# A change to a kernel

A Trainium2 kernel in Tile. Each change is traced through the code before it is run; then its result is given, and at the end why.

## The inputs

The reference program's inputs, by name, type and shape:

~~~text
L0_attn_x: float32 [8, 1024, 512]
L0_attn_W_in: float32 [512, 2048]
L0_attn_conv_w: float32 [1024, 1, 4]
L0_attn_conv_b: float32 [1024]
L0_attn_W_x: float32 [1024, 33]
L0_attn_A_log: float32 [1024, 16]
L0_attn_D_param: float32 [1024]
L0_attn_dt_bias: float32 [1024]
L0_attn_W_out: float32 [1024, 512]
L0_ffn_w_gate: float32 [1408, 512]
L0_ffn_w_up: float32 [1408, 512]
L0_ffn_w_down: float32 [512, 1408]
~~~

## The kernel

This version passes the check below.

~~~python
from contextlib import ExitStack
import concourse.bass as bass
import concourse.tile as tile
from concourse import mybir
from concourse.masks import make_identity
from concourse._compat import with_exitstack
F32 = mybir.dt.float32
BF16 = mybir.dt.bfloat16
U32 = mybir.dt.uint32
AF = mybir.ActivationFunctionType
ALU = mybir.AluOpType
AX = mybir.AxisListType
PSUM = bass.MemoryType.PSUM
DRAM = bass.MemoryType.DRAM
P = 128
BLK = 16
EXPONENT = 0x7F800000
SIGN = 0x80000000
EPS = 1e-5
TINY = 1e-12
DOWN = 1.0 - 2.0**-23
ROUND = 1.5 * 2.0**22
T = 512
SG = 4
D4 = P // SG
NQ = P // D4
NG = 4
FB = 256
HIDDEN = 31
SPLIT = 10
QUIET = 8
def blocks(ap):
    return ap.rearrange("p (n b) -> p n b", b=BLK)
def spread(scale, n):
    return scale.unsqueeze(2).to_broadcast([P, n, BLK])
def quantize_weight(nc, pool, w, K, name):
    n = K // BLK
    wa = pool.tile([P, K], F32, tag="wa", name=f"wa_{name}")
    nc.scalar.activation(wa, w, AF.Abs)
    top = pool.tile([P, n], F32, tag="top", name=f"top_{name}")
    nc.vector.tensor_reduce(top, blocks(wa), AX.X, ALU.max)
    sc = pool.tile([P, n], F32, tag="sc", name=f"sc_{name}")
    nc.vector.tensor_scalar(sc, top, 1.0 / 6.0, None, ALU.mult)
    rem = pool.tile([P, n], F32, tag="rem", name=f"rem_{name}")
    nc.vector.scalar_tensor_tensor(rem, sc, -4.0, top, ALU.mult, ALU.add)
    nc.vector.scalar_tensor_tensor(rem, sc, -2.0, rem, ALU.mult, ALU.add)
    nc.vector.scalar_tensor_tensor(sc, rem, 1.0 / 6.0, sc, ALU.mult, ALU.add)
    nc.vector.tensor_scalar(sc, sc, TINY, None, ALU.max)
    lv = pool.tile([P, K], BF16, tag="lv", name=f"lv_{name}", bufs=1)
    for step, mid in enumerate((5.0, 3.5, 2.5, 1.75, 1.25, 0.75, 0.25)):
        over = lv
        if step:
            over = pool.tile([P, K], BF16, tag="over", name=f"over_{name}_{step}", bufs=1)
        nc.vector.scalar_tensor_tensor(
            blocks(over), spread(sc, n), mid, blocks(wa), ALU.mult, ALU.is_lt
        )
        if step in (1, 3):
            nc.vector.scalar_tensor_tensor(lv, lv, 2.0, over, ALU.mult, ALU.add)
        elif step:
            nc.vector.tensor_tensor(lv, lv, over, ALU.add)
    nc.vector.scalar_tensor_tensor(
        blocks(wa), blocks(lv), 0.5, spread(sc, n), ALU.mult, ALU.mult
    )
    nc.vector.scalar_tensor_tensor(
        w.bitcast(U32), w.bitcast(U32), SIGN, wa.bitcast(U32), ALU.bitwise_and, ALU.bitwise_or
    )
def quantize(nc, pool, x, K, name):
    n = K // BLK
    sc = pool.tile([P, n], F32, tag="qs", name=f"qs_{name}")
    nc.vector.tensor_reduce(sc, blocks(x), AX.X, ALU.max, apply_absolute_value=True)
    nc.vector.tensor_scalar(sc, sc, 1.0 / 6.0, TINY, ALU.mult, ALU.max)
    rs = pool.tile([P, n], F32, tag="qr", name=f"qr_{name}")
    nc.vector.reciprocal(rs, sc)
    nc.vector.tensor_scalar(rs, rs, DOWN, None, ALU.mult)
    v = pool.tile([P, K], F32, tag="qv", name=f"qv_{name}", bufs=1)
    nc.vector.tensor_tensor(blocks(v), blocks(x), spread(rs, n), ALU.mult)
    m = pool.tile([P, K], F32, tag="qm", name=f"qm_{name}", bufs=1)
    nc.vector.tensor_scalar(m.bitcast(U32), v.bitcast(U32), EXPONENT, None, ALU.bitwise_and)
    nc.vector.tensor_scalar(m, m, 1.0, ROUND, ALU.max, ALU.mult)
    nc.vector.tensor_tensor(v, v, m, ALU.add)
    nc.vector.tensor_tensor(v, v, m, ALU.subtract)
    nc.vector.tensor_tensor(blocks(v), blocks(v), spread(sc, n), ALU.mult)
    return v
class Net:
    def __init__(self, tc, ctx, x, W_in, conv_w, conv_b, W_x, A_log, D_param, dt_bias, W_out,
                 w_gate, w_up, w_down, out):
        self.tc, self.nc = tc, tc.nc
        nc = self.nc
        B, L, self.DM = x.shape
        self.x = x.rearrange("b l h -> (b l) h")
        self.out = out.rearrange("b l h -> (b l) h")
        self.DI, self.DS = A_log.shape
        self.FF = w_gate.shape[0]
        self.KM, self.J, self.KF = self.DM // P, self.DI // P, self.FF // P
        self.NS = 2 * self.DS + 1
        self.H0 = conv_w.shape[2] - 1
        self.steps = L // T
        self.n = B * L // T
        self.TT = T // P
        J, DS, DM = self.J, self.DS, self.DM
        dram = ctx.enter_context(tc.tile_pool(name="scratch", bufs=1, space=DRAM))
        self.dpool = ctx.enter_context(tc.tile_pool(name="md", bufs=2, space=DRAM))
        cpool = ctx.enter_context(tc.tile_pool(name="mc", bufs=1))
        self.pool = ctx.enter_context(tc.tile_pool(name="mp", bufs=2))
        self.p_a = ctx.enter_context(tc.tile_pool(name="p_a", bufs=2, space=PSUM))
        self.p_y = ctx.enter_context(tc.tile_pool(name="p_y", bufs=1, space=PSUM))
        self.p_mm = ctx.enter_context(tc.tile_pool(name="p_mm", bufs=3, space=PSUM))
        def scratch(name, shape):
            return dram.tile(shape, F32, tag=name, name=name)
        n = range(self.n)
        self.xnT_d = [scratch(f"xnT{c}", [P, self.KM, T]) for c in n]
        self.xqT_d = [scratch(f"xqT{c}", [P, self.KM, T]) for c in n]
        self.hT_d = [scratch(f"hT{c}", [P, self.KF, T]) for c in n]
        self.r_d = [scratch(f"rd{t}", [P, DM]) for t in range(self.n * self.TT)]
        self.r_seen = set()
        self.pieces = [(f, min(FB, self.FF - f)) for f in range(0, self.FF, FB)]
        self.gu_d = [
            scratch(f"gu{i}", [P, 2, self.KM, w]) for i, (_, w) in enumerate(self.pieces)
        ]
        self.dT_d = scratch("dT", [P, self.KF, DM])
        self.weights_of = (w_gate, w_up, w_down)
        ident = cpool.tile([P, P], F32, tag="ident", name="ident")
        make_identity(nc, ident)
        self.ident = ident
        self.eps = cpool.tile([P, 1], F32, tag="eps", name="eps")
        nc.vector.memset(self.eps, EPS)
        self.Wx = cpool.tile([P, J, self.NS], F32, tag="Wx", name="Wx")
        nc.scalar.dma_start(self.Wx, W_x.rearrange("(j p) n -> p j n", p=P))
        self.Wout = cpool.tile([P, J, DM], F32, tag="Wout", name="Wout")
        nc.scalar.dma_start(self.Wout, W_out.rearrange("(j p) m -> p j m", p=P))
        self.cw = cpool.tile([P, J, self.H0 + 1], F32, tag="cw", name="cw")
        nc.scalar.dma_start(self.cw, conv_w.rearrange("(j p) o c -> p j (o c)", p=P))
        vecs = []
        for name, v in (("cb", conv_b), ("dtb", dt_bias), ("Dp", D_param)):
            vt = cpool.tile([P, J], F32, tag=name, name=name)
            nc.scalar.dma_start(vt, v.rearrange("(j p) -> p j", p=P))
            vecs.append(vt)
        self.cb, self.dtb, Dp = vecs
        self.A = cpool.tile([P, J * NQ, NG], F32, tag="A", name="A")
        self.state = cpool.tile([P, J * NQ, NG], F32, tag="state", name="state")
        A_all = self.pool.tile([P, J * NQ, DS], F32, tag="z", name="A_all", bufs=1)
        for s in range(SG):
            rows = slice(s * D4, (s + 1) * D4)
            nc.scalar.dma_start(A_all[rows], A_log.rearrange("(g d) n -> d g n", d=D4))
            nc.scalar.activation(
                self.A[rows],
                A_all[rows].rearrange("d g (q s) -> d g q s", s=SG)[:, :, :, s],
                AF.Exp,
            )
        nc.vector.tensor_scalar(self.A, self.A, -1.0, None, ALU.mult)
        self.summed = cpool.tile([P, D4], F32, tag="summed", name="summed")
        nc.vector.tensor_tensor(self.summed, ident[:, :D4], ident[:, D4 : 2 * D4], ALU.add)
        for s in range(2, SG):
            nc.vector.tensor_tensor(
                self.summed, self.summed, ident[:, s * D4 : (s + 1) * D4], ALU.add
            )
        self.Dd = cpool.tile([P, J, P], F32, tag="Dd", name="Dd")
        for j in range(J):
            nc.vector.tensor_scalar(self.Dd[:, j, :], ident, Dp[:, j : j + 1], None, ALU.mult)
        self.Win_v = W_in.rearrange("(k p) n -> p k n", p=P)
    def transposed(self, pp, src, n, name):
        nc = self.nc
        st = pp.tile([P, 8, P], F32, tag="st", name=f"st_{name}")
        for k0 in range(0, n, 4):
            kn = min(4, n - k0)
            pt = self.p_mm.tile([P, 4, P], F32, tag="mm", name=f"pt_{name}_{k0}")
            for k in range(kn):
                nc.tensor.transpose(pt[:, k, :], src[:, (k0 + k) * P : (k0 + k + 1) * P], self.ident)
            nc.scalar.copy(st[:, k0 : k0 + kn, :], pt[:, :kn, :])
        return st
    def prepare_gate_up(self, pp, g, r0):
        nc = self.nc
        w = self.weights_of[g]
        rn = min(2, self.KF - r0)
        wt = pp.tile([P, 2, self.DM], F32, tag="wt", name=f"wt_{g}_{r0}")
        nc.sync.dma_start(
            wt[:, :rn, :], w[r0 * P : (r0 + rn) * P, :].rearrange("(r p) k -> p r k", p=P)
        )
        flat = wt[:, :rn, :].rearrange("p r k -> p (r k)")
        quantize_weight(nc, pp, flat, rn * self.DM, f"{g}_{r0}")
        st = self.transposed(pp, flat, rn * self.KM, f"{g}_{r0}")
        for r in range(rn):
            f, o = divmod((r0 + r) * P, FB)
            nc.sync.dma_start(
                self.gu_d[f][:, g, :, o : o + P], st[:, r * self.KM : (r + 1) * self.KM, :]
            )
    def prepare_down(self, pp, r, k0):
        nc = self.nc
        kn = min(8, self.KF - k0)
        wt = pp.tile([P, 2 * self.DM], F32, tag="wt", name=f"wt_d_{r}_{k0}")
        nc.sync.dma_start(
            wt[:, : kn * P], self.weights_of[2][r * P : (r + 1) * P, k0 * P : (k0 + kn) * P]
        )
        quantize_weight(nc, pp, wt[:, : kn * P], kn * P, f"d_{r}_{k0}")
        st = self.transposed(pp, wt, kn, f"d_{r}_{k0}")
        nc.sync.dma_start(self.dT_d[:, k0 : k0 + kn, r * P : (r + 1) * P], st[:, :kn, :])
    def normalize(self, pp, c, half):
        nc = self.nc
        G = self.TT // 2
        H = self.DM
        name = f"{c}_{half}"
        t0 = c * T + half * G * P
        xg = pp.tile([P, G, H], F32, tag="wt", name=f"xg_{name}")
        nc.sync.dma_start(xg, self.x[t0 : t0 + G * P, :].rearrange("(i p) h -> p i h", p=P))
        stats = pp.tile([P, G, 6], F32, tag="stat", name=f"stat_{name}")
        mv = pp.tile([P, G, 2], F32, tag="mv", name=f"mv_{name}")
        for i in range(G):
            nc.vector.bn_stats(stats[:, i, :], xg[:, i, :])
            nc.vector.bn_aggr(mv[:, i, :], stats[:, i, :])
        var = mv[:, :, 1]
        rstd = pp.tile([P, G], F32, tag="rstd", name=f"rstd_{name}")
        nc.scalar.activation(rstd, var, AF.Sqrt, bias=self.eps)
        nc.vector.reciprocal(rstd, rstd)
        err = pp.tile([P, G], F32, tag="err", name=f"err_{name}")
        nc.vector.tensor_tensor(err, rstd, rstd, ALU.mult)
        nc.vector.scalar_tensor_tensor(err, var, EPS, err, ALU.add, ALU.mult)
        nc.vector.tensor_scalar(err, err, -0.5, 1.5, ALU.mult, ALU.add)
        nc.vector.tensor_tensor(rstd, rstd, err, ALU.mult)
        xn = pp.tile([P, G, H], F32, tag="wa", name=f"xn_{name}")
        for i in range(G):
            nc.vector.tensor_scalar(
                xn[:, i, :], xg[:, i, :], mv[:, i, 0:1], rstd[:, i : i + 1],
                ALU.subtract, ALU.mult,
            )
        flat = xn.rearrange("p i h -> p (i h)")
        xq = quantize(nc, pp, flat, G * H, f"x{name}")
        for src, dst in ((flat, self.xnT_d), (xq, self.xqT_d)):
            st = self.transposed(pp, src, G * self.KM, f"{dst[c].name}_{half}")
            for i in range(G):
                o = (half * G + i) * P
                nc.sync.dma_start(
                    dst[c][:, :, o : o + P], st[:, i * self.KM : (i + 1) * self.KM, :]
                )
    def begin(self, c):
        nc = self.nc
        s = Step()
        s.c, s.first, s.last = c, c % self.steps == 0, c % self.steps == self.steps - 1
        H0 = self.H0
        s.xT = self.pool.tile([P, self.KM, H0 + T], F32, tag="xT", name=f"xT_{c}", bufs=1)
        if s.first:
            nc.gpsimd.memset(s.xT[:, :, :H0], 0.0)
        else:
            nc.sync.dma_start(s.xT[:, :, :H0], self.xnT_d[c - 1][:, :, T - H0 :])
        nc.sync.dma_start(s.xT[:, :, H0:], self.xnT_d[c])
        s.xc = self.pool.tile([P, self.J, T], F32, tag="xc", name=f"xc_{c}", bufs=1)
        s.z, s.xz_d, s.dd_d, s.reps = {}, [None] * self.J, [None] * self.J, [None] * self.J
        return s
    def weights(self, s, j, off, name):
        w = self.pool.tile([P, self.KM, P], F32, tag="w", name=f"w{name}_{s.c}_{j}")
        self.nc.sync.dma_start(w, self.Win_v[:, :, off + j * P : off + (j + 1) * P])
        return w
    def project_x(self, s, j):
        nc, c, H0 = self.nc, s.c, self.H0
        TH = T // 2
        w = self.weights(s, j, 0, "x")
        for i in range(2):
            px = self.p_mm.tile([P, T], F32, tag="mm", name=f"px_{c}_{j}_{i}")
            for k in range(self.KM):
                nc.tensor.matmul(
                    px[:, : H0 + TH], w[:, k, :], s.xT[:, k, i * TH : i * TH + H0 + TH],
                    start=(k == 0), stop=(k == self.KM - 1),
                )
            ca = s.xc[:, j, i * TH : (i + 1) * TH]
            nc.scalar.activation(
                ca, px[:, H0 : H0 + TH], AF.Identity,
                bias=self.cb[:, j : j + 1], scale=self.cw[:, j, H0 : H0 + 1],
            )
            for k in range(H0):
                nc.vector.scalar_tensor_tensor(
                    ca, px[:, k : k + TH], self.cw[:, j, k : k + 1], ca, ALU.mult, ALU.add
                )
            yield
    def project_z(self, s, j):
        nc, c = self.nc, s.c
        w = self.weights(s, j, self.DI, "z")
        h, i = divmod(j, 2)
        if i == 0:
            s.z[h] = self.pool.tile([P, 2, T], F32, tag="z", name=f"z_{c}_{h}", bufs=1)
        pz = self.p_mm.tile([P, T], F32, tag="mm", name=f"pz_{c}_{j}")
        for k in range(self.KM):
            nc.tensor.matmul(
                pz, w[:, k, :], s.xT[:, k, self.H0 :], start=(k == 0), stop=(k == self.KM - 1)
            )
        nc.scalar.copy(s.z[h][:, i, :], pz)
    def silus(self, s, h):
        nc = self.nc
        xs = s.xc[:, 2 * h : 2 * h + 2, :]
        nc.scalar.activation(xs, xs, AF.Silu)
        nc.scalar.activation(s.z[h], s.z[h], AF.Silu)
        for i, j in enumerate((2 * h, 2 * h + 1)):
            d = self.dpool.tile([P, 2, T], F32, tag=f"xz{j}", name=f"xz_{s.c}_{j}")
            nc.sync.dma_start(d[:, 0, :], s.xc[:, j, :])
            nc.sync.dma_start(d[:, 1, :], s.z[h][:, i, :])
            s.xz_d[j] = d
    def parameters(self, s):
        nc, c = self.nc, s.c
        ps = self.p_mm.tile([P, T], F32, tag="mm", name=f"ps_{c}")
        for j in range(self.J):
            nc.tensor.matmul(
                ps[: self.NS, :], self.Wx[:, j, :], s.xc[:, j, :],
                start=(j == 0), stop=(j == self.J - 1),
            )
            if j == 3:
                yield
        ssm = self.pool.tile([P, T], F32, tag="row", name=f"ssm_{c}", bufs=1)
        nc.scalar.copy(ssm[: self.NS, :], ps[: self.NS, :])
        s.ssm_d = self.dpool.tile([self.NS, T], F32, tag="ssm_d", name=f"ssm_d_{c}")
        nc.sync.dma_start(s.ssm_d, ssm[: self.NS, :])
        s.row = self.pool.tile([P, T], F32, tag="row", name=f"row_{c}", bufs=1)
        nc.sync.dma_start(
            s.row, s.ssm_d[2 * self.DS : self.NS, :].to_broadcast([P, T])
        )
        s.B, s.C = [None] * NG, [None] * NG
    def fetch_bc(self, s, q):
        for name, list_, r0 in (("B", s.B, 0), ("C", s.C, self.DS)):
            t = self.pool.tile([P, T], F32, tag=f"{name}{q}", name=f"{name}{q}_{s.c}", bufs=1)
            for i in range(SG):
                r = r0 + q * SG + i
                self.nc.sync.dma_start(
                    t[i * D4 : (i + 1) * D4, :], s.ssm_d[r : r + 1, :].to_broadcast([D4, T])
                )
            list_[q] = t
    def steps_of(self, s, h):
        nc, c = self.nc, s.c
        for j in (2 * h, 2 * h + 1):
            dd = self.pool.tile([P, 2, T], F32, tag="dd", name=f"dd_{c}_{j}")
            nc.scalar.activation(dd[:, 0, :], s.row, AF.Softplus, bias=self.dtb[:, j : j + 1])
            nc.gpsimd.tensor_tensor(dd[:, 1, :], dd[:, 0, :], s.xc[:, j, :], ALU.mult)
            d = self.dpool.tile([P, 2, T], F32, tag=f"ddd{j}", name=f"ddd_{c}_{j}")
            nc.sync.dma_start(d, dd)
            s.dd_d[j] = d
    def fetch(self, s, j):
        r = self.pool.tile([P, NQ, 2, T], F32, tag="rep", name=f"rep_{s.c}_{j}")
        for n in range(SG):
            self.nc.sync.dma_start(
                r[n * D4 : (n + 1) * D4], s.dd_d[j].rearrange("(g d) o t -> d g o t", d=D4)
            )
        s.reps[j] = r
    def ahead(self, s):
        for h in range(self.J // 2):
            for j in (2 * h, 2 * h + 1):
                yield from self.project_x(s, j)
                self.project_z(s, j)
                yield
            self.silus(s, h)
            yield
        yield from self.parameters(s)
        yield
        for h in range(0, self.J // 2, 2):
            self.steps_of(s, h)
            self.steps_of(s, h + 1)
            yield
        self.fetch(s, 0)
        yield
    def scan(self, s, j, q, py, pieces):
        nc, c = self.nc, s.c
        rep = s.reps[j]
        hcs = []
        for h in range(0, NQ, 2):
            ah = self.p_a.tile([P, 2, T], F32, tag="ah", name=f"ah_{c}_{j}_{q}_{h}")
            g = j * NQ + h
            for i in range(2):
                nc.scalar.activation(
                    ah[:, i, :], rep[:, h + i, 0, :], AF.Exp,
                    scale=self.A[:, g + i, q : q + 1],
                )
            u = self.pool.tile([P, 2, T], F32, tag="u", name=f"u_{c}_{j}_{q}_{h}")
            nc.gpsimd.tensor_tensor(
                u, rep[:, h : h + 2, 1, :], s.B[q].unsqueeze(1).to_broadcast([P, 2, T]), ALU.mult
            )
            for i in range(2):
                nc.vector.tensor_tensor_scan(
                    ah[:, i, :], ah[:, i, :], u[:, i, :],
                    0.0 if s.first else self.state[:, g + i, q : q + 1],
                    ALU.mult, ALU.add,
                )
            if not s.last:
                nc.vector.tensor_copy(self.state[:, g : g + 2, q], ah[:, :, T - 1])
            hc = self.pool.tile([P, 2, T], F32, tag="hc", name=f"hc_{c}_{j}_{q}_{h}", bufs=3)
            nc.vector.tensor_tensor(
                hc, ah, s.C[q].unsqueeze(1).to_broadcast([P, 2, T]), ALU.mult
            )
            hcs.append(hc)
            if h == 0:
                next(pieces)
        if q == 0:
            py.append(self.p_y.tile([P, T], F32, tag="py", name=f"py_{c}_{j}"))
            xz = self.pool.tile([P, 2, T], F32, tag="xz", name=f"xzr_{c}_{j}")
            nc.sync.dma_start(xz, s.xz_d[j])
            py.append(xz)
            nc.tensor.matmul(py[0], self.Dd[:, j, :], xz[:, 0, :], start=True, stop=False)
        for i in range(NQ):
            nc.tensor.matmul(
                py[0][i * D4 : (i + 1) * D4, :], self.summed, hcs[i // 2][:, i % 2, :],
                start=False, stop=(q == NG - 1),
            )
        next(pieces)
    def gate(self, s, j, py):
        if j == 0:
            s.y = self.pool.tile([P, self.J, T], F32, tag="y", name=f"y_{s.c}", bufs=1)
        self.nc.vector.tensor_tensor(s.y[:, j, :], py[0], py[1][:, 1, :], ALU.mult)
    def add(self, t, po):
        nc = self.nc
        tok = slice(t * P, (t + 1) * P)
        r = self.pool.tile([P, self.DM], F32, tag="r", name=f"r_{t}_{t in self.r_seen}")
        nc.sync.dma_start(r, self.r_d[t] if t in self.r_seen else self.x[tok, :])
        nc.vector.tensor_tensor(r, r, po, ALU.add)
        nc.sync.dma_start(self.out[tok, :] if t in self.r_seen else self.r_d[t], r)
        self.r_seen.add(t)
    def finish(self, s):
        nc = self.nc
        for i in range(self.TT):
            t = s.c * self.TT + i
            po = self.p_mm.tile([P, self.DM], F32, tag="mm", name=f"po_{t}")
            for j in range(self.J):
                nc.tensor.matmul(
                    po, s.y[:, j, i * P : (i + 1) * P], self.Wout[:, j, :],
                    start=(j == 0), stop=(j == self.J - 1),
                )
                if j == 3:
                    yield
            self.add(t, po)
            yield
    def gate_up(self, fp, c):
        nc = self.nc
        xq = fp.tile([P, self.KM, T], F32, tag="xq", name=f"xq_{c}", bufs=1)
        nc.sync.dma_start(xq, self.xqT_d[c])
        last = None
        def load(n):
            w = fp.tile([P, 2, self.KM, self.pieces[n][1]], F32, tag="gu", name=f"gu_{c}_{n}")
            nc.sync.dma_start(w, self.gu_d[n])
            return w
        def matmuls(n, w, g, pair):
            width = self.pieces[n][1]
            pm = self.p_mm.tile([P, 2, width], F32, tag="mm", name=f"p{'gu'[g]}_{c}_{n}_{pair}")
            for i in range(2):
                t = (2 * pair + i) * P
                for k in range(self.KM):
                    nc.tensor.matmul(
                        pm[:, i, :], xq[:, k, t : t + P], w[:, g, k, :],
                        start=(k == 0), stop=(k == self.KM - 1),
                    )
            return pm
        def quant(n, h):
            K = self.TT * self.pieces[n][1]
            return n, quantize(nc, fp, h.rearrange("p i f -> p (i f)"), K, f"h{c}_{n}")
        def put(n, hq):
            width = self.pieces[n][1]
            hv = hq.rearrange("p (i f) -> p i f", f=width)
            st = fp.tile([P, FB // P, T], F32, tag="hT", name=f"hT_{c}_{n}", bufs=1)
            for b in range(width // P):
                pt = self.p_mm.tile([P, T], F32, tag="mm", name=f"pth_{c}_{n}_{b}")
                for i in range(self.TT):
                    nc.tensor.transpose(
                        pt[:, i * P : (i + 1) * P], hv[:, i, b * P : (b + 1) * P], self.ident
                    )
                nc.scalar.copy(st[:, b, :], pt)
            k0 = self.pieces[n][0] // P
            nc.sync.dma_start(
                self.hT_d[c][:, k0 : k0 + width // P, :], st[:, : width // P, :]
            )
        w = load(0)
        for n in range(len(self.pieces)):
            width = self.pieces[n][1]
            nxt = load(n + 1) if n + 1 < len(self.pieces) else None
            pg = [matmuls(n, w, 0, 0)]
            yield
            pg.append(matmuls(n, w, 0, 1))
            yield
            h = fp.tile([P, self.TT, width], F32, tag="h", name=f"h_{c}_{n}")
            for pair in range(2):
                nc.scalar.activation(h[:, 2 * pair : 2 * pair + 2, :], pg[pair], AF.Silu)
            if last is not None:
                last = quant(*last)
            pu = [matmuls(n, w, 1, 0)]
            yield
            nc.vector.tensor_tensor(h[:, :2, :], h[:, :2, :], pu[0], ALU.mult)
            pu.append(matmuls(n, w, 1, 1))
            yield
            nc.vector.tensor_tensor(h[:, 2:, :], h[:, 2:, :], pu[1], ALU.mult)
            if last is not None:
                put(*last)
                yield
            last, w = (n, h), nxt
        last = quant(*last)
        yield
        put(*last)
        yield
    def down(self, fp, dT, t):
        nc = self.nc
        c, i = divmod(t, self.TT)
        h = fp.tile([P, self.KF, P], F32, tag="hTr", name=f"hTr_{t}")
        nc.sync.dma_start(h, self.hT_d[c][:, :, i * P : (i + 1) * P])
        po = self.p_mm.tile([P, self.DM], F32, tag="mm", name=f"pod_{t}")
        for k in range(self.KF):
            nc.tensor.matmul(
                po, h[:, k, :], dT[:, k, :], start=(k == 0), stop=(k == self.KF - 1)
            )
            if k in (3, 7):
                yield
        self.add(t, po)
        yield
    def run(self):
        tc, nc, n = self.tc, self.nc, self.n
        KF = self.KF
        with tc.tile_pool(name="prep", bufs=2) as pp:
            for half in range(2):
                self.normalize(pp, 0, half)
            s = self.begin(0)
            first = self.ahead(s)
            work = [lambda g=g, r=r: self.prepare_gate_up(pp, g, r)
                    for r in range(0, KF, 2) for g in range(2)]
            work += [lambda r=r, k=k: self.prepare_down(pp, r, k)
                     for r in range(self.KM) for k in range(0, KF, 8)]
            work += [lambda c=c, h=h: self.normalize(pp, c, h)
                     for c in range(1, n) for h in range(2)]
            for w in work:
                w()
                next(first, None)
            for _ in first:
                pass
            for q in range(NG):
                self.fetch_bc(s, q)
        with ExitStack() as ffn:
            fp = ffn.enter_context(tc.tile_pool(name="ff", bufs=2))
            hidden = (p for c in range(n) for p in self.gate_up(fp, c))
            s, done = self.sweep(s, None, range(SPLIT), hidden, n * HIDDEN)
        with ExitStack() as ffn:
            fp = ffn.enter_context(tc.tile_pool(name="fd", bufs=2))
            dT = fp.tile([P, KF, self.DM], F32, tag="dT", name="dT", bufs=1)
            nc.sync.dma_start(dT, self.dT_d)
            order = [*range(SPLIT, n), *range(SPLIT)]
            downs = (
                p for c in order for i in range(self.TT)
                for p in self.down(fp, dT, c * self.TT + i)
            )
            s, done = self.sweep(s, done, range(SPLIT, n), downs, n * self.TT * 3)
        self.pending.pop()()
        for _ in self.finish(done):
            pass
    def sweep(self, s, done, chunks, others, count):
        per = 2 * NG * self.J
        free = len(chunks) * (per - QUIET)
        made = slots = 0
        def slot_work(pieces_of):
            nonlocal made, slots
            ends, nexts, n_next = pieces_of
            k = put = 0
            while True:
                if self.pending:
                    self.pending.pop()()
                if k < QUIET:
                    next(ends, None)
                else:
                    slots += 1
                    while put < n_next * (k - QUIET + 1) / (per - QUIET - 6):
                        put += 1
                        next(nexts, None)
                    while made < count * slots / free:
                        made += 1
                        next(others, None)
                if k == per - 1:
                    for it in (ends, nexts):
                        for _ in it:
                            pass
                k += 1
                yield
        for c in chunks:
            nxt = self.begin(c + 1) if c + 1 < self.n else None
            pieces = slot_work((
                self.finish(done) if done is not None else iter(()),
                self.ahead(nxt) if nxt is not None else iter(()),
                33,
            ))
            for j in range(self.J):
                py = []
                if j + 1 < self.J:
                    self.fetch(s, j + 1)
                for q in range(NG):
                    self.scan(s, j, q, py, pieces)
                    if j == self.J - 1 and nxt is not None:
                        self.fetch_bc(nxt, q)
                self.pending.append(lambda s=s, j=j, py=py: self.gate(s, j, py))
            done, s = s, nxt
        for _ in others:
            pass
        return s, done
    pending: list = []
class Step:
    pass
@with_exitstack
def mamba_ffn_kernel(
    ctx: ExitStack,
    tc: tile.TileContext,
    x: bass.AP,
    W_in: bass.AP,
    conv_w: bass.AP,
    conv_b: bass.AP,
    W_x: bass.AP,
    A_log: bass.AP,
    D_param: bass.AP,
    dt_bias: bass.AP,
    W_out: bass.AP,
    w_gate: bass.AP,
    w_up: bass.AP,
    w_down: bass.AP,
    out: bass.AP,
):
    Net(
        tc, ctx, x, W_in, conv_w, conv_b, W_x, A_log, D_param, dt_bias, W_out, w_gate, w_up,
        w_down, out,
    ).run()
_INS = [
    "L0_attn_x", "L0_attn_W_in", "L0_attn_conv_w", "L0_attn_conv_b", "L0_attn_W_x",
    "L0_attn_A_log", "L0_attn_D_param", "L0_attn_dt_bias", "L0_attn_W_out",
    "L0_ffn_w_gate", "L0_ffn_w_up", "L0_ffn_w_down",
]
def kernel(**inputs):
    import numpy as _np
    import concourse.bacc as _bacc
    import concourse.tile as _tile
    from concourse import mybir as _mybir
    from concourse.bass_utils import run_bass_kernel_spmd as _run
    nc = _bacc.Bacc("TRN2", target_bir_lowering=False, num_devices=1)
    arrays, args = {}, []
    for name in _INS:
        a = _np.ascontiguousarray(inputs[name])
        arrays[f"in_{name}_dram"] = a
        args.append(
            nc.dram_tensor(
                f"in_{name}_dram", a.shape, _mybir.dt.from_np(a.dtype), kind="ExternalInput"
            ).ap()
        )
    args.append(
        nc.dram_tensor(
            "out_0_dram", inputs["L0_attn_x"].shape, _mybir.dt.float32, kind="ExternalOutput"
        ).ap()
    )
    with _tile.TileContext(nc) as tc:
        mamba_ffn_kernel(tc, *args)
    r = _run(nc, [arrays], core_ids=[0])
    return r.results[0]["out_0_dram"]
~~~

## The check

Each version is built for the chip and then run in the instruction-level simulator with its race detector on. The run must end, and the outputs must be finite and agree with the reference within bounds. A version can fail by a data race, a semaphore race, a deadlock, NaN or inf, wrong values, a read of memory that it has not written, or a refusal by the build. The simulator fills memory that was never written with NaN and refuses most reads of bytes that still belong to an earlier tile. Tile gives a tile its slot at its first write; tiles of one tag take their slots in the order in which the code first writes them, while other ready work may be reordered; a deadlock over slots is found when the kernel is built.

## Change 1, to the kernel above

~~~diff
--- before.py
+++ after.py
@@ -1,3 +1,4 @@
+import math
 from contextlib import ExitStack
 import concourse.bass as bass
 import concourse.tile as tile
@@ -14,21 +15,22 @@
 DRAM = bass.MemoryType.DRAM
 P = 128
 BLK = 16
-EXPONENT = 0x7F800000
 SIGN = 0x80000000
 EPS = 1e-5
 TINY = 1e-12
 DOWN = 1.0 - 2.0**-23
-ROUND = 1.5 * 2.0**22
+STEEP = 0.47 * math.log(2.0)
+LEAST = math.log(1.05 * 2.0**22)
 T = 512
 SG = 4
 D4 = P // SG
 NQ = P // D4
 NG = 4
 FB = 256
-HIDDEN = 31
+HIDDEN = 37
 SPLIT = 10
-QUIET = 8
+LATE = 1
+QUIET = LATE + 8
 def blocks(ap):
     return ap.rearrange("p (n b) -> p n b", b=BLK)
 def spread(scale, n):
@@ -64,7 +66,12 @@
     nc.vector.scalar_tensor_tensor(
         w.bitcast(U32), w.bitcast(U32), SIGN, wa.bitcast(U32), ALU.bitwise_and, ALU.bitwise_or
     )
-def quantize(nc, pool, x, K, name):
+def step_of(nc, pool, v, K, steep, name):
+    m = pool.tile([P, K], BF16, tag="qm", name=f"qm_{name}", bufs=1)
+    nc.scalar.activation(m, v, AF.Abs)
+    nc.scalar.activation(m, m, AF.Exp, bias=steep, scale=STEEP)
+    return m
+def quantize(nc, pool, x, K, steep, name):
     n = K // BLK
     sc = pool.tile([P, n], F32, tag="qs", name=f"qs_{name}")
     nc.vector.tensor_reduce(sc, blocks(x), AX.X, ALU.max, apply_absolute_value=True)
@@ -74,9 +81,7 @@
     nc.vector.tensor_scalar(rs, rs, DOWN, None, ALU.mult)
     v = pool.tile([P, K], F32, tag="qv", name=f"qv_{name}", bufs=1)
     nc.vector.tensor_tensor(blocks(v), blocks(x), spread(rs, n), ALU.mult)
-    m = pool.tile([P, K], F32, tag="qm", name=f"qm_{name}", bufs=1)
-    nc.vector.tensor_scalar(m.bitcast(U32), v.bitcast(U32), EXPONENT, None, ALU.bitwise_and)
-    nc.vector.tensor_scalar(m, m, 1.0, ROUND, ALU.max, ALU.mult)
+    m = step_of(nc, pool, v, K, steep, name)
     nc.vector.tensor_tensor(v, v, m, ALU.add)
     nc.vector.tensor_tensor(v, v, m, ALU.subtract)
     nc.vector.tensor_tensor(blocks(v), blocks(v), spread(sc, n), ALU.mult)
@@ -124,6 +129,8 @@
         self.ident = ident
         self.eps = cpool.tile([P, 1], F32, tag="eps", name="eps")
         nc.vector.memset(self.eps, EPS)
+        self.steep = cpool.tile([P, 1], F32, tag="steep", name="steep")
+        nc.vector.memset(self.steep, LEAST)
         self.Wx = cpool.tile([P, J, self.NS], F32, tag="Wx", name="Wx")
         nc.scalar.dma_start(self.Wx, W_x.rearrange("(j p) n -> p j n", p=P))
         self.Wout = cpool.tile([P, J, DM], F32, tag="Wout", name="Wout")
@@ -223,7 +230,7 @@
                 ALU.subtract, ALU.mult,
             )
         flat = xn.rearrange("p i h -> p (i h)")
-        xq = quantize(nc, pp, flat, G * H, f"x{name}")
+        xq = quantize(nc, pp, flat, G * H, self.steep, f"x{name}")
         for src, dst in ((flat, self.xnT_d), (xq, self.xqT_d)):
             st = self.transposed(pp, src, G * self.KM, f"{dst[c].name}_{half}")
             for i in range(G):
@@ -352,7 +359,7 @@
             yield
         self.fetch(s, 0)
         yield
-    def scan(self, s, j, q, py, pieces):
+    def scan(self, s, j, q, pieces):
         nc, c = self.nc, s.c
         rep = s.reps[j]
         hcs = []
@@ -364,7 +371,7 @@
                     ah[:, i, :], rep[:, h + i, 0, :], AF.Exp,
                     scale=self.A[:, g + i, q : q + 1],
                 )
-            u = self.pool.tile([P, 2, T], F32, tag="u", name=f"u_{c}_{j}_{q}_{h}")
+            u = self.pool.tile([P, 2, T], F32, tag="u", name=f"u_{c}_{j}_{q}_{h}", bufs=3)
             nc.gpsimd.tensor_tensor(
                 u, rep[:, h : h + 2, 1, :], s.B[q].unsqueeze(1).to_broadcast([P, 2, T]), ALU.mult
             )
@@ -376,29 +383,43 @@
                 )
             if not s.last:
                 nc.vector.tensor_copy(self.state[:, g : g + 2, q], ah[:, :, T - 1])
-            hc = self.pool.tile([P, 2, T], F32, tag="hc", name=f"hc_{c}_{j}_{q}_{h}", bufs=3)
+            hc = self.pool.tile([P, 2, T], F32, tag="hc", name=f"hc_{c}_{j}_{q}_{h}", bufs=4)
             nc.vector.tensor_tensor(
                 hc, ah, s.C[q].unsqueeze(1).to_broadcast([P, 2, T]), ALU.mult
             )
             hcs.append(hc)
-            if h == 0:
-                next(pieces)
+            for later in [self.later.pop(0) for _ in list(self.later)]:
+                later()
+            if h:
+                self.later.append(lambda: self.sum_states(s, j, q, hcs))
+            next(pieces)
+    def sum_states(self, s, j, q, hcs):
+        nc, c = self.nc, s.c
         if q == 0:
-            py.append(self.p_y.tile([P, T], F32, tag="py", name=f"py_{c}_{j}"))
-            xz = self.pool.tile([P, 2, T], F32, tag="xz", name=f"xzr_{c}_{j}")
-            nc.sync.dma_start(xz, s.xz_d[j])
-            py.append(xz)
-            nc.tensor.matmul(py[0], self.Dd[:, j, :], xz[:, 0, :], start=True, stop=False)
+            s.py = self.p_y.tile([P, T], F32, tag="py", name=f"py_{c}_{j}")
+            nc.tensor.matmul(s.py, self.Dd[:, j, :], s.xcr, start=True, stop=False)
         for i in range(NQ):
             nc.tensor.matmul(
-                py[0][i * D4 : (i + 1) * D4, :], self.summed, hcs[i // 2][:, i % 2, :],
+                s.py[i * D4 : (i + 1) * D4, :], self.summed, hcs[i // 2][:, i % 2, :],
                 start=False, stop=(q == NG - 1),
             )
-        next(pieces)
-    def gate(self, s, j, py):
+        if q == 0:
+            self.fetch_x(s, j + 1)
+        if q == NG - 1:
+            self.later.append(lambda: self.gate(s, j))
+    def fetch_x(self, s, j):
+        if j < self.J:
+            s.xcr = self.pool.tile([P, T], F32, tag="xcr", name=f"xcr_{s.c}_{j}", bufs=1)
+            self.nc.sync.dma_start(s.xcr, s.xz_d[j][:, 0, :])
+    def fetch_z(self, s, j):
+        if j < self.J:
+            s.zr = self.pool.tile([P, T], F32, tag="zr", name=f"zr_{s.c}_{j}", bufs=1)
+            self.nc.sync.dma_start(s.zr, s.xz_d[j][:, 1, :])
+    def gate(self, s, j):
         if j == 0:
             s.y = self.pool.tile([P, self.J, T], F32, tag="y", name=f"y_{s.c}", bufs=1)
-        self.nc.vector.tensor_tensor(s.y[:, j, :], py[0], py[1][:, 1, :], ALU.mult)
+        self.nc.vector.tensor_tensor(s.y[:, j, :], s.py, s.zr, ALU.mult)
+        self.fetch_z(s, j + 1)
     def add(self, t, po):
         nc = self.nc
         tok = slice(t * P, (t + 1) * P)
@@ -426,9 +447,11 @@
         xq = fp.tile([P, self.KM, T], F32, tag="xq", name=f"xq_{c}", bufs=1)
         nc.sync.dma_start(xq, self.xqT_d[c])
         last = None
-        def load(n):
-            w = fp.tile([P, 2, self.KM, self.pieces[n][1]], F32, tag="gu", name=f"gu_{c}_{n}")
-            nc.sync.dma_start(w, self.gu_d[n])
+        def load(n, g):
+            w = fp.tile(
+                [P, self.KM, self.pieces[n][1]], F32, tag="gu", name=f"w{'gu'[g]}_{c}_{n}", bufs=3
+            )
+            nc.sync.dma_start(w, self.gu_d[n][:, g])
             return w
         def matmuls(n, w, g, pair):
             width = self.pieces[n][1]
@@ -437,13 +460,39 @@
                 t = (2 * pair + i) * P
                 for k in range(self.KM):
                     nc.tensor.matmul(
-                        pm[:, i, :], xq[:, k, t : t + P], w[:, g, k, :],
+                        pm[:, i, :], xq[:, k, t : t + P], w[:, k, :],
                         start=(k == 0), stop=(k == self.KM - 1),
                     )
             return pm
-        def quant(n, h):
+        def scales(n, h):
+            blk = self.TT * self.pieces[n][1] // BLK
+            flat = h.rearrange("p i f -> p (i f)")
+            pm = self.p_mm.tile([P, 2, blk], F32, tag="mm", name=f"ptop_{c}_{n}")
+            nc.vector.tensor_reduce(
+                pm[:, 0, :], blocks(flat), AX.X, ALU.max, apply_absolute_value=True
+            )
+            nc.vector.tensor_scalar(pm[:, 1, :], pm[:, 0, :], 1.0 / 6.0, TINY, ALU.mult, ALU.max)
+            sc = fp.tile([P, blk], F32, tag="sc", name=f"sc_{c}_{n}")
+            nc.vector.tensor_copy(sc, pm[:, 1, :])
+            nc.vector.reciprocal(pm[:, 0, :], pm[:, 1, :])
+            rs = fp.tile([P, blk], F32, tag="rs", name=f"rs_{c}_{n}")
+            nc.vector.tensor_scalar(rs, pm[:, 0, :], DOWN, None, ALU.mult)
+            return n, flat, sc, rs
+        def rounding(n, flat, sc, rs):
             K = self.TT * self.pieces[n][1]
-            return n, quantize(nc, fp, h.rearrange("p i f -> p (i f)"), K, f"h{c}_{n}")
+            v = fp.tile([P, K], F32, tag="qv", name=f"qv_{c}_{n}")
+            nc.gpsimd.tensor_tensor(blocks(v), blocks(flat), spread(rs, K // BLK), ALU.mult)
+            yield
+            m = step_of(nc, fp, v, K, self.steep, f"{c}_{n}")
+            yield
+            nc.gpsimd.tensor_tensor(v, v, m, ALU.add)
+            yield
+            nc.gpsimd.tensor_tensor(v, v, m, ALU.subtract)
+            yield
+            nc.gpsimd.tensor_tensor(blocks(v), blocks(v), spread(sc, K // BLK), ALU.mult)
+            yield
+            yield
+            put(n, v)
         def put(n, hq):
             width = self.pieces[n][1]
             hv = hq.rearrange("p (i f) -> p i f", f=width)
@@ -459,33 +508,40 @@
             nc.sync.dma_start(
                 self.hT_d[c][:, k0 : k0 + width // P, :], st[:, : width // P, :]
             )
-        w = load(0)
+        rounding_now = []
+        def advance():
+            for r in list(rounding_now):
+                if next(r, True):
+                    rounding_now.remove(r)
+        wg = load(0, 0)
         for n in range(len(self.pieces)):
             width = self.pieces[n][1]
-            nxt = load(n + 1) if n + 1 < len(self.pieces) else None
-            pg = [matmuls(n, w, 0, 0)]
-            yield
-            pg.append(matmuls(n, w, 0, 1))
-            yield
-            h = fp.tile([P, self.TT, width], F32, tag="h", name=f"h_{c}_{n}")
+            wu = load(n, 1)
+            advance()
+            pg = [matmuls(n, wg, 0, 0)]
+            yield
+            advance()
+            pg.append(matmuls(n, wg, 0, 1))
+            if n + 1 < len(self.pieces):
+                wg = load(n + 1, 0)
+            yield
+            advance()
+            h = fp.tile([P, self.TT, width], F32, tag="h", name=f"h_{c}_{n}", bufs=1)
             for pair in range(2):
                 nc.scalar.activation(h[:, 2 * pair : 2 * pair + 2, :], pg[pair], AF.Silu)
-            if last is not None:
-                last = quant(*last)
-            pu = [matmuls(n, w, 1, 0)]
-            yield
+            pu = [matmuls(n, wu, 1, 0)]
+            yield
+            advance()
             nc.vector.tensor_tensor(h[:, :2, :], h[:, :2, :], pu[0], ALU.mult)
-            pu.append(matmuls(n, w, 1, 1))
-            yield
+            pu.append(matmuls(n, wu, 1, 1))
+            yield
+            advance()
             nc.vector.tensor_tensor(h[:, 2:, :], h[:, 2:, :], pu[1], ALU.mult)
-            if last is not None:
-                put(*last)
-                yield
-            last, w = (n, h), nxt
-        last = quant(*last)
-        yield
-        put(*last)
-        yield
+            rounding_now.append(rounding(*scales(n, h)))
+            yield
+        while rounding_now:
+            advance()
+            yield
     def down(self, fp, dT, t):
         nc = self.nc
         c, i = divmod(t, self.TT)
@@ -503,6 +559,7 @@
     def run(self):
         tc, nc, n = self.tc, self.nc, self.n
         KF = self.KF
+        order = {mybir.EngineType.PE}
         with tc.tile_pool(name="prep", bufs=2) as pp:
             for half in range(2):
                 self.normalize(pp, 0, half)
@@ -524,18 +581,21 @@
         with ExitStack() as ffn:
             fp = ffn.enter_context(tc.tile_pool(name="ff", bufs=2))
             hidden = (p for c in range(n) for p in self.gate_up(fp, c))
-            s, done = self.sweep(s, None, range(SPLIT), hidden, n * HIDDEN)
+            with tc.manual_schedule(engines=order):
+                s, done = self.sweep(s, None, range(SPLIT), hidden, n * HIDDEN)
         with ExitStack() as ffn:
             fp = ffn.enter_context(tc.tile_pool(name="fd", bufs=2))
             dT = fp.tile([P, KF, self.DM], F32, tag="dT", name="dT", bufs=1)
             nc.sync.dma_start(dT, self.dT_d)
-            order = [*range(SPLIT, n), *range(SPLIT)]
+            steps = [*range(SPLIT, n), *range(SPLIT)]
             downs = (
-                p for c in order for i in range(self.TT)
+                p for c in steps for i in range(self.TT)
                 for p in self.down(fp, dT, c * self.TT + i)
             )
-            s, done = self.sweep(s, done, range(SPLIT, n), downs, n * self.TT * 3)
-        self.pending.pop()()
+            with tc.manual_schedule(engines=order):
+                s, done = self.sweep(s, done, range(SPLIT, n), downs, n * self.TT * 3)
+        while self.later:
+            self.later.pop(0)()
         for _ in self.finish(done):
             pass
     def sweep(self, s, done, chunks, others, count):
@@ -547,10 +607,12 @@
             ends, nexts, n_next = pieces_of
             k = put = 0
             while True:
-                if self.pending:
-                    self.pending.pop()()
+                if k == LATE:
+                    self.fetch_x(s, 0)
+                    self.fetch_z(s, 0)
                 if k < QUIET:
-                    next(ends, None)
+                    if k >= LATE:
+                        next(ends, None)
                 else:
                     slots += 1
                     while put < n_next * (k - QUIET + 1) / (per - QUIET - 6):
@@ -573,19 +635,17 @@
                 33,
             ))
             for j in range(self.J):
-                py = []
                 if j + 1 < self.J:
                     self.fetch(s, j + 1)
                 for q in range(NG):
-                    self.scan(s, j, q, py, pieces)
+                    self.scan(s, j, q, pieces)
                     if j == self.J - 1 and nxt is not None:
                         self.fetch_bc(nxt, q)
-                self.pending.append(lambda s=s, j=j, py=py: self.gate(s, j, py))
             done, s = s, nxt
         for _ in others:
             pass
         return s, done
-    pending: list = []
+    later: list = []
 class Step:
     pass
 @with_exitstack
~~~

### Trace

1. The hunks, in order.
   - Constants: `STEEP`, `LEAST`, `HIDDEN = 37`, `LATE = 1`, `QUIET = 9`.
   - `step_of`: a BF16 `qm` from two ScalarE activations replaces the exponent mask in `quantize`.
   - New constant tile `steep`.
   - `scan`: `u` gets 3 slots and `hc` 4. The matmuls move to `sum_states`, queued on `self.later`. `xz` splits into `xcr` and `zr`, one slot each, and `gate` is queued.
   - `gate_up`: `gu` is loaded per matrix with 3 slots. `scales` works in a PSUM `mm` tile, and `rounding` is a generator on GpSimd.
   - `run`/`sweep`: `manual_schedule` on PE, `order` renamed to `steps`, fetches at `k == LATE`, the pending list replaced.

2. Arithmetic of `step_of`. Is the rounding step still right? m = 1.05·2^22·2^(0.47|v|).
   - At v=0, m is about 1.047·2^22 in BF16, so v+m has a spacing of 0.5.
   - m reaches 2^23 at |v| = log2(1.90476)/0.47 = 1.978. Any threshold from 1.75 to 2.25 gives the same result, since both steps round to 2 there.
   - m reaches 2^24 at |v| = 1.9296/0.47 = 4.106, inside 3.5 to 4.5, where both steps give 4.
   - At 6, 1.05·2^2.82 = 7.41, below 8, so the spacing stays 2.
   - BF16 rounding of |v| moves a threshold by about 0.01 to 0.02, and rounding of m by about the same. The Trainium skill (ScalarE activation LUTs) gives exp errors of some 165 ULP, which is negligible.
   - m is a multiple of 2^15, so ties go to even as with the old constant. If m lands exactly on 2^23 and v is negative, the finer step 0.5 still gives -2.
   
   Values hold.

3. Operands of `step_of`. `bias=steep` is a `[P, 1]` tile written by `nc.vector.memset(self.steep, LEAST)` in the constructor, before any `normalize`. The float32 `v` plus BF16 `m` into float32 is an ordinary mixed input. In place `nc.scalar.activation(m, m, AF.Exp, ...)` is elementwise. Closed.

4. Slot count. J=8 follows from the passing values: NG=4 gives per=64, and 33 pieces of `ahead` are 8·3+4+1+1+2+1. With QUIET=9, `put < 33*(k-8)/49` reaches 33 at k=57. `fetch_bc(nxt, 0)` comes after scan (j=7,q=0), whose slots are 56 and 57, so `ssm_d` and `s.B` exist. `finish` has 4·2=8 pieces and `ends` is called at k=1..8, which is eight calls. Closed.

5. Order of `later`. Chunk 0:
   - scan(0,0): h=0 runs nothing, then k=0. h=2 queues `sum_states(0,0)`, then k=1 runs `fetch_x(s,0)` and `fetch_z(s,0)`.
   - scan(0,1) h=0 runs `sum_states(0,0)`, which reads `s.xcr`, already assigned; it then calls `fetch_x(s,1)`.
   - Middle: `sum_states(0,3)` at scan(1,0) h=0 queues the gate. The gate runs at h=2, reads `s.py` and `s.zr`, then calls `fetch_z(s,1)`. `s.py` is replaced only at scan(1,1) h=0.
   - Chunk boundary: scan(c,0,0) h=0 runs the old chunk's last sum, h=2 its last gate. Then k=1 starts `finish(done)`, after all of `y` is written.
   - Is the new `y` (one slot) written before `finish` has read the old one? `finish`'s last piece is k=8, reached in scan(1,0) h=0. `gate(s,0)` runs in that scan's h=2, later. Closed.
   - End: `while self.later` runs the sum, then the gate it appended, then `finish`.
   
   The lambda captures arguments of its own `scan` call, so no late binding. In `slot_work`, `s` is the current chunk, since it is rebound only after the chunk's last slot.

6. `hc`: when `sum_states(q)` is written, two of q and one of q+1 live, three of four slots. `u` is consumed at once. `xcr`'s reader precedes the next fetch, and so does `zr`'s. `xz_d` is written by `silus` in the chunk before. Closed.

7. Does a slot cycle arise in `mm` (3 slots), with PE now pinned to written order? Tiles held across yields:
   - `gate_up` holds at most `pg[0]`, `pg[1]`. Both Silus read them before `pu` is written.
   - `pu[0]` is read before `pu[1]` is written, and `pu[1]` before `ptop`.
   - `finish` holds one `po`, only at k=1..8, when `others` is not advanced: 2+1=3.
   - `parameters` holds one `ps` across a yield, when `ends` is exhausted: 2+1=3.
   - `px`, `pz`, `pth` are local. Worst case is `put` inside `advance()`.
   
   `put` is the seventh `next` of `rounding`. Created in piece 5 of n, calls 1–5 fall in pieces 1–5 of n+1, call 6 in piece 1 of n+2, call 7 in piece 2 of n+2. There only `pg[0]` is live: `pg[0]`+`pth`+`ps` = 3. Had it fallen in piece 3, four would be needed. It does not.
   
   In the tail no `pg` is live. In the second sweep `down` holds one `pod`. Every instruction in written order can therefore proceed, and pinning PE to that order adds no cycle.

8. Other `gate_up` tags.
   - `gu` (3): at most wg, wu and one prefetch. `wg1` is loaded after `wg0`'s last matmul, and `wu1` after `wu0`'s.
   - `h` (1): read last by call 1 in piece 1 of n+1, and rewritten in piece 3.
   - `qv` (2): v_n lives from piece 1 of n+1 to piece 2 of n+2, so two overlap.
   - `qm` (1): calls 2 to 4, not overlapping the next.
   - `sc`, `rs` (2): released by call 5 and call 1.
   
   Piece count: six pieces from the old 5·6+1=31. New: 6·5=30 plus seven tail advances = 37 = `HIDDEN`. `next(r, True)` returns None on a yield and True at the end, so removal is right. Closed.

9. Operands of `scales`. VectorE reads and writes float32 in PSUM, one PSUM input each, as the Trainium skill (PSUM) allows. `rs` and `sc` go to SBUF, so GpSimd's `blocks(v)`, `spread(rs, ...)` and `m` are all SBUF. A later matmul on that bank has `start=True` at its first k, so leftover data is not added. `self.gu_d[n][:, g]` is `[P, KM, w]`, matching `w`. Closed.

10. Space with DM=512: `mp` gains 4 (u) + 4 (hc) + 4 (xcr, zr) − 8 (xz) = +4 KiB. `ff` falls from about 45 to 39 KiB, `qm` in `prep` by 2 KiB, leaving `prep` near 37 KiB. The largest phase shrinks. PSUM stays 4+1+3 banks.

11. `down` before `finish` of one chunk: `r_seen` swaps the operands of a sum, and the DRAM tile `r_d[t]` carries the dependency. `steps` has the same contents as the old list. The printed text omits `manual_schedule`'s body; only its engine set is visible.

12. No fault was met. The riskiest new access is the `mm` slot taken by `put` while `pg[0]` and `ps` are live under fixed PE order. It is closed by the transposes falling in piece 2, and by both Silus preceding `pu`. The forecast is a pass, with the remaining doubt on the unseen scheduling call.

Verdict before the run: it passes the check (chance of passing: 83 in 100).

### Result

The version passed the check. It also gave the right result on a Trainium2 chip.

## Why change 1 passed

A near version was refused by the build:

~~~text
ValueError: I-3915: Engine Pool is invalid for TensorScalarPtr instruction. Must be DVE. A scalar_tensor_tensor runs only on the Vector engine (DVE), and the compiler refuses the program. Use nc.vector.scalar_tensor_tensor
  line 608, in slot_work: next(others, None)
  line 573, in <genexpr>: hidden = (p for c in range(n) for p in self.gate_up(fp, c))
  line 512, in gate_up: next(rounds, None)
  line 478, in rounding: nc.gpsimd.scalar_tensor_tensor(v, m, ROUND, v, ALU.add, ALU.add)
~~~

From that version to this one (the hunks that bear on the fault; 12 others are left out):

~~~diff
--- before.py
+++ after.py
@@ -15,10 +16,10 @@
 P = 128
 BLK = 16
-EXPONENT = 0x7F800000
 SIGN = 0x80000000
 EPS = 1e-5
 TINY = 1e-12
 DOWN = 1.0 - 2.0**-23
-ROUND = 1.5 * 2.0**22
+STEEP = 0.47 * math.log(2.0)
+LEAST = math.log(1.05 * 2.0**22)
 T = 512
 SG = 4
@@ -65,5 +67,10 @@
         w.bitcast(U32), w.bitcast(U32), SIGN, wa.bitcast(U32), ALU.bitwise_and, ALU.bitwise_or
     )
-def quantize(nc, pool, x, K, name):
+def step_of(nc, pool, v, K, steep, name):
+    m = pool.tile([P, K], BF16, tag="qm", name=f"qm_{name}", bufs=1)
+    nc.scalar.activation(m, v, AF.Abs)
+    nc.scalar.activation(m, m, AF.Exp, bias=steep, scale=STEEP)
+    return m
+def quantize(nc, pool, x, K, steep, name):
     n = K // BLK
     sc = pool.tile([P, n], F32, tag="qs", name=f"qs_{name}")
@@ -125,6 +130,6 @@
         self.eps = cpool.tile([P, 1], F32, tag="eps", name="eps")
         nc.vector.memset(self.eps, EPS)
-        self.less = cpool.tile([P, 1], F32, tag="less", name="less")
-        nc.vector.memset(self.less, -ROUND)
+        self.steep = cpool.tile([P, 1], F32, tag="steep", name="steep")
+        nc.vector.memset(self.steep, LEAST)
         self.Wx = cpool.tile([P, J, self.NS], F32, tag="Wx", name="Wx")
         nc.scalar.dma_start(self.Wx, W_x.rearrange("(j p) n -> p j n", p=P))
@@ -465,21 +484,14 @@
             nc.gpsimd.tensor_tensor(blocks(v), blocks(flat), spread(rs, K // BLK), ALU.mult)
             yield
-            m = fp.tile([P, K], F32, tag="qm", name=f"qm_{c}_{n}", bufs=1)
-            for k in range(0, K, 512):
-                pe = self.p_mm.tile([P, 512], F32, tag="mm", name=f"pe_{c}_{n}_{k}")
-                nc.vector.tensor_scalar(
-                    pe.bitcast(U32), v[:, k : k + 512].bitcast(U32), EXPONENT, None,
-                    ALU.bitwise_and,
-                )
-                nc.scalar.activation(
-                    m[:, k : k + 512], pe, AF.Relu, bias=self.less, scale=ROUND
-                )
-            yield
-            nc.gpsimd.scalar_tensor_tensor(v, m, ROUND, v, ALU.add, ALU.add)
-            yield
-            nc.gpsimd.scalar_tensor_tensor(v, v, ROUND, m, ALU.subtract, ALU.subtract)
+            m = step_of(nc, fp, v, K, self.steep, f"{c}_{n}")
+            yield
+            nc.gpsimd.tensor_tensor(v, v, m, ALU.add)
+            yield
+            nc.gpsimd.tensor_tensor(v, v, m, ALU.subtract)
             yield
             nc.gpsimd.tensor_tensor(blocks(v), blocks(v), spread(sc, K // BLK), ALU.mult)
-            yield n, v
+            yield
+            yield
+            put(n, v)
         def put(n, hq):
             width = self.pieces[n][1]
~~~

The easiest place to break was the set of instructions given to GpSimd in `rounding`. The near version was refused there: the message says a `scalar_tensor_tensor` on Pool is invalid, "Must be DVE", and names `nc.gpsimd.scalar_tensor_tensor(v, m, ROUND, v, ALU.add, ALU.add)`. That form was used because `m` held only the excess over `ROUND`, so each step had to add or subtract two things. The subtracting line after it has the same instruction and would likely be refused too (not run).

This version lets `step_of` put the whole rounding constant into `m`, through `bias=steep` and `LEAST`. One two-input operation per step is then enough: `nc.gpsimd.tensor_tensor(v, v, m, ALU.add)` and the `ALU.subtract` after it. `TENSOR_TENSOR` add on GPSIMD is an operation the Trainium skill's GPSIMD page describes, and all operands are SBUF tiles, which Pool needs because it has no PSUM access. The rule that decides comes from the message. The values hold because `m` crosses 2^23 at |v| near 1.98 and 2^24 near 4.11, where both neighbouring steps round alike. `scalar_tensor_tensor` remains only under `nc.vector`.

The trace in hindsight. The forecast was right. Step 7 gave the pass its main support: with the transposes in piece 2, `pg[0]`, `pth` and `ps` fill the three `mm` slots, and that recounts correctly. One step has a false number: step 4, "reaches 33 at k=57". At k=56 the bound is 33·48/49 = 32.3, so `put` is already 33 there; the conclusion stands. Step 9 closes the memory of the GpSimd operands but not whether Pool takes the instruction itself, which is where the near version failed. Steps 11 and 12 left `manual_schedule` unseen; the result settles that it is accepted with PE alone and makes no slot cycle here.

To carry over. When elementwise work moves to GpSimd, check each instruction form as well as its operands' memory: a `scalar_tensor_tensor` is Vector only, while this kernel's `tensor_tensor` add, subtract and mult on SBUF tiles are accepted.
